# A change to a kernel

A Trainium2 kernel in raw Bass. Each change is traced through the code before it is run; then its result is given, and at the end why.

## The inputs

The reference program's inputs, by name, type and shape:

~~~text
x: float32 [32, 128, 256]
ctx_1024: float32 [32, 128, 256]
g_xattn: float32 [1]
g_ffn: float32 [1]
L0_ffn_routing_W: float32 [8, 256]
L0_ffn_expert_bias: float32 [8]
L0_ffn_sW1: float32 [256, 128]
L0_ffn_sb1: float32 [128]
L0_ffn_sW2: float32 [128, 256]
L0_ffn_sb2: float32 [256]
L0_ffn_rW1: float32 [8, 256, 128]
L0_ffn_rb1: float32 [8, 128]
L0_ffn_rW2: float32 [8, 128, 256]
L0_ffn_rb2: float32 [8, 256]
~~~

## The kernel

This version passes the check below. Parts that the changes do not touch are left out, as marked.

~~~python
from contextlib import ExitStack
import concourse.bass as bass
from concourse import mybir
ALU = mybir.AluOpType
ACT = mybir.ActivationFunctionType
AX = mybir.AxisListType
F32 = mybir.dt.float32
F16 = mybir.dt.float16
BF16 = mybir.dt.bfloat16
I32 = mybir.dt.int32
P = 128
BIG = 1e30
LN_EPS = 1e-5
QB = 4
LAG = 2
RING = 4
SEG = 16
ROWS = 4
CH = 4
def build_kernel(nc, x, ctx_in, g_xattn, g_ffn, routing_W, expert_bias, sW1, sb1, sW2, sb2,
                 rW1, rb1, rW2, rb2, out):
    B, S, DM = x.shape
    E, H = rW1.shape[0], rW1.shape[2]
    NE = E + 1
    NB = 6 * E + 3
    KT = DM // P
    NCH = B // CH
    W = S // QB
    LANES = P // (QB * QB)
    T = S + LAG * (QB - 1)
    TOK = CH * S
    assert S == P and B == QB * LANES and H == P and DM == 2 * P and W == 32
    shift = [[(l - LANES * k) % 32 for l in range(32)] for k in range(QB)]
    ctx = ExitStack()
    with ctx:
        def sb(name, shape, dt=F32):
            return ctx.enter_context(nc.sbuf_tensor(name, shape, dt))
        def sem(name):
            return ctx.enter_context(nc.semaphore(name))
        xt = sb("xt", [P, B, DM])
        ct = sb("ct", [P, B, DM])
        w1 = sb("w1", [P, 2, KT, NE, H], F16)
        w2 = sb("w2", [P, 2, NE, DM], F16)
        b1row = sb("b1row", [NE, H])
        b1 = sb("b1", [P, NE])
        b2 = sb("b2", [NE, DM])
        rw = sb("rw", [E, DM])
# ... lines 48 to 50 left out
        norm = sb("norm", [P, 5])
# ... lines 52 to 80 left out
        XT = 2 * CH * DM
# ... lines 82 to 89 left out
        BO = 2 * KT * NE * H + 2 * SEG * W
# ... lines 91 to 100 left out
        FW = (T + 1) * W // 2
        DL = arenaF[:, 0:FW].bitcast(F16)
        LF = arenaF[:, FW:2 * FW].bitcast(F16)
# ... lines 104 to 114 left out
        HO = CH * DM + TOK
# ... lines 116 to 124 left out
        R = sb("R", [P, RING, W + 1])
        M = sb("M", [P, RING, W + 1])
# ... lines 127 to 134 left out
        VH = sb("VH", [P, S + 1])
# ... lines 136 to 161 left out
        bank = [ctx.enter_context(nc.psum_tensor(f"bank{i}", [P, 512], F32)) for i in range(8)]
# ... lines 163 to 165 left out
        w_in, passed = sem("w_in"), sem("passed")
# ... lines 167 to 181 left out
        bulk, turned, cand_r, dV_r, tab_ps, tab_r, spread_r = (sem(n) for n in (
            "bulk", "turned", "cand_r", "dV_r", "tab_ps", "tab_r", "spread_r"))
        b_part, b_in = sem("b_part"), sem("b_in")
        zero_r, above_r, relu_r, part_r = (sem(n) for n in ("zero_r", "above_r", "relu_r", "part_r"))
        walk = sem("walk")
        vT, vTc, low_r = sem("vT"), sem("vTc"), sem("low_r")
        mask_r, al, x1_r, st2, mv2, ve, rs2, xn2_r, x2_ps, x2_r = (sem(n) for n in (
            "mask_r", "al", "x1_r", "st2", "mv2", "ve", "rs2", "xn2_r", "x2_ps", "x2_r"))
        lg_ps, lg_r, spa, spb, pw, rt, cfT_ps, cfT_r = (sem(n) for n in (
            "lg_ps", "lg_r", "spa", "spb", "pw", "rt", "cfT_ps", "cfT_r"))
        h_ps, h_r, cb_ps, hs_r, y_e, y_r, o_r, o_out = (sem(n) for n in (
            "h_ps", "h_r", "cb_ps", "hs_r", "y_e", "y_r", "o_r", "o_out"))
        dist = nc.dram_tensor("dist", (B, S, S), F32, kind="Internal").ap()
        block = ctx.enter_context(nc.Block())
        x_v = x.rearrange("b s d -> s b d")
        c_v = ctx_in.rearrange("b s d -> s b d")
        o_v = out.rearrange("b s d -> s b d")
        N_W = 12
        pXT = [bank[k][:, 0:DM] for k in range(2)]
        pCT = [bank[2 + k][:, 0:DM] for k in range(2)]
        pAB = [bank[CH + k][:, 0:S] for k in range(CH)]
        pPrep = bank[3]
        pSum = bank[2][:, 0:4]
        pCsum = bank[2][:, 8:8 + NCH]
        pTab = [bank[4 + k][:, :].rearrange("p (q w) -> p q w", q=QB) for k in range(4)]
        BEFORE = 10
        NTAB = S // ROWS
        NSEG = S // SEG
        TAIL = NSEG * SEG
        CUT = 3 * S // 4
        PARTS = [(CUT - 32 * (n + 1), CUT - 32 * n) for n in range(3)]
        pE = [bank[k // 2][:, DM * (k % 2):DM * (k % 2) + DM] for k in range(CH)]
        pLg = bank[0][:, DM:DM + CH * E].rearrange("p (k e) -> p k e", e=E)
        pX = [bank[k][:, :].bitcast(F16).rearrange("p (k i n) -> p k i n", k=2, n=S) for k in range(2)]
        pC = bank[1][0:NB, 0:TOK // 2].bitcast(BF16)
        pH = [bank[2][:, :], bank[3][:, :]]
        pCb = [bank[4][:, :], bank[7][:, :]]
        pY = [bank[5 + k // 2][:, DM * (k % 2):DM * (k % 2) + DM] for k in range(CH)]
        def col(tile, c, k):
            return tile[:, bass.ds(CH * c + k, 1)] if not isinstance(c, int) else tile[:, CH * c + k:CH * c + k + 1]
        def row(tile, c, k):
            if isinstance(c, int):
                return tile[:, CH * c + k, :]
            return tile[:, bass.ds(CH * c + k, 1), :].rearrange("p a n -> p (a n)")
        def hbuf(par, s):
            return (par + s) % 2
        def schedule(eng, front, ffn):
            for part in front(0, 0):
                part()
            ffn(0, 0, front(1, 1))
            with eng.Fori(0, NCH // 2 - 2) as n:
                ffn(2 * n + 1, 1, front(2 * n + 2, 0))
                ffn(2 * n + 2, 0, front(2 * n + 3, 1))
            ffn(NCH - 3, 1, front(NCH - 2, 0))
            ffn(NCH - 2, 0, front(NCH - 1, 1))
            ffn(NCH - 1, 1, [])
        def first_chunk(c):
            return isinstance(c, int) and c == 0
        def fetch(eng, c, blocks):
            eng.wait_ge(spilled[c], 16)
            for q in blocks:
                lane = 32 * (CH * c // LANES) + LANES * q + CH * c % LANES
                eng.dma_start(Dall[lane:lane + CH, 1:W + 1, LAG * q:LAG * q + S],
                              dist[CH * c:CH * c + CH, W * q:W * q + W, :]).then_inc(dall, 16)
        @block.sync
        def _(sync):
            def load(c):
                if c >= 2:
                    sync.wait_ge(x_in[c % 2], 16 * (c // 2))
                sync.dma_start(xt[:, CH * c:CH * c + CH, :], x_v[:, CH * c:CH * c + CH, :]).then_inc(x_in[c % 2], 16)
                sync.dma_start(ct[:, CH * c:CH * c + CH, :], c_v[:, CH * c:CH * c + CH, :]).then_inc(c_in[c], 16)
            def spill(c):
                sync.wait_ge(dst_r, CH * c + 2 * CH)
                sync.dma_start(dist[CH * c:CH * c + CH].rearrange("b w s -> w b s"),
                               Dst[:, CH * c:CH * c + CH, :]).then_inc(spilled[c], 16)
# ... lines 257 to 267 left out
            for r, part in enumerate((0, 0, 0, 1, 2, 1)):
                sync.dma_start(bias[E * r:E * r + E, :], b2part[0:E, part, :]).then_inc(b_in, 16)
            for part in range(3):
                sync.dma_start(bias[6 * E + part:6 * E + part + 1, :], b2part[E:NE, part, :]).then_inc(b_in, 16)
            with sync.Fori(0, NCH - 1) as c:
                sync.wait_ge(o_r, CH * c + 2 * CH)
# ... lines 274 to 279 left out
        def _(pool):
# ... lines 281 to 288 left out
            def root_of(c):
                pool.wait_ge(stats, 2 * CH * c + 2 * CH)
                nc.gpsimd.tensor_scalar(var2[:, c % 2, :], mv[:, c % 2, :, 1], LN_EPS, None, ALU.add).then_inc(ve, 1)
                pool.wait_ge(ve, c + 1)
                nc.gpsimd.tensor_tensor(rstd2[:, c % 2, :], var2[:, c % 2, :], neghalf[:, :], ALU.pow).then_inc(rs2, 1)
            def squares(c):
                r = c % 2
                for k in range(CH):
                    pool.wait_ge(sqh_r, CH * c + k + 1)
                    nc.gpsimd.tensor_tensor(sqs[:, r, k, :], sq[:, r, k, 0:P], sq[:, r, k, P:DM], ALU.add).then_inc(sq_r, 1)
            root_of(0)
            root_of(1)
# ... lines 301 to 319 left out
            for k in range(3):
                pool.wait_ge(lane_c, 3 + k)
                nc.gpsimd.affine_select(out=sel3[:, :, :], in_=sel3[:, :, :], compare_op=ALU.not_equal, fill=1.0,
                                        base=-E * k, pattern=[[-1, E], [0, P]],
                                        channel_multiplier=1).then_inc(lane_c if k < 2 else consts, 1)
            pool.wait_ge(dall, 16 * NCH * QB)
            pool.dma_start(w1f[:, :, E, :], sW1.rearrange("(k p) h -> p k h", p=P)).then_inc(w_in, 16)
            for k in range(KT):
                pool.dma_start(w1f[:, k, 0:E, :],
                               rW1[:, P * k:P * k + P, :].rearrange("e p h -> p e h")).then_inc(w_in, 16)
            pool.dma_start(w2fv[:, E, :], sW2).then_inc(w_in, 16)
            pool.dma_start(w2fv[:, 0:E, :], rW2.rearrange("e h d -> h e d")).then_inc(w_in, 16)
            pool.dma_start(b1row[0:E, :], rb1).then_inc(w_in, 16)
            pool.dma_start(b1row[E:NE, :], sb1.rearrange("(a h) -> a h", a=1)).then_inc(w_in, 16)
            pool.dma_start(b2[0:E, :], rb2).then_inc(w_in, 16)
            pool.dma_start(b2[E:NE, :], sb2.rearrange("(a h) -> a h", a=1)).then_inc(w_in, 16)
            pool.dma_start(rw[:, :], routing_W).then_inc(w_in, 16)
            pool.dma_start(ebias[:, :],
                           expert_bias.rearrange("(a e) -> a e", a=1).to_broadcast([P, E])).then_inc(w_in, 16)
            pool.dma_start(gates[:, 0:1], g_xattn.rearrange("(a e) -> a e", a=1).to_broadcast([P, 1])).then_inc(w_in, 16)
            pool.dma_start(gates[:, 1:2], g_ffn.rearrange("(a e) -> a e", a=1).to_broadcast([P, 1])).then_inc(w_in, 16)
            count = [0]
            def own(ins):
                ins.then_inc(own_r, 1)
                count[0] += 1
                pool.wait_ge(own_r, count[0])
# ... lines 346 to 351 left out
            own(nc.gpsimd.tensor_tensor(wscale[:, 0:3], wsum[:, 0:3], neghalf[:, 0:3], ALU.pow))
            nc.gpsimd.tensor_scalar(wscale[:, 0:3], wscale[:, 0:3], 16384.0, None, ALU.mult).then_inc(wscale_r, 1)
            own(nc.gpsimd.tensor_tensor(norm[:, :], wsum[:, :], half[:, 0:5], ALU.pow))
            own(nc.gpsimd.tensor_scalar(bound[:, :], norm[:, 0:2], float(DM) ** 0.5, None, ALU.mult))
# ... lines 356 to 376 left out
            for n in range(NSEG):
                here = slice(W * SEG * n, W * SEG * (n + 1))
                pool.wait_ge(turned, 2 * n + 1)
                nc.gpsimd.tensor_tensor(cand[:, here], cand[:, here], iotaJ[:, here], ALU.add).then_inc(cand_r, 1)
                pool.wait_ge(turned, 2 * n + 2)
                pool.wait_ge(cand_r, 2 * n + 1)
                nc.gpsimd.tensor_tensor(cand[:, here], cand[:, here], turnedLF[:, n % 2, :], ALU.add).then_inc(cand_r, 1)
            pool.wait_ge(costs, T + 1)
            nc.gpsimd.memset(V2[:, 0:CUT, 0:1], 0.0).then_inc(zero_r, 1)
            pool.wait_ge(bulk, BEFORE)
            def above(n):
                lo, hi = PARTS[n]
                nc.gpsimd.tensor_tensor(candv[:, lo:hi, :], candv[:, lo:hi, :],
                                        left[:, 0, lo:hi].unsqueeze(2).to_broadcast([P, hi - lo, W]),
                                        ALU.subtract).then_inc(above_r, 1)
            def increments(n):
                lo, hi = PARTS[n]
                pool.wait_ge(zero_r, 1)
                pool.wait_ge(relu_r, n + 1)
                nc.gpsimd.tensor_tensor(dVv[:, lo:hi, :], V2[:, lo:hi, 1:W + 1], V2[:, lo:hi, 0:W],
                                        ALU.subtract).then_inc(part_r, 1)
            above(0)
            above(1)
            increments(0)
            above(2)
            increments(1)
            increments(2)
            for c in range(NCH):
                pool.wait_ge(cth_r, 2 * c + 2)
                nc.gpsimd.tensor_tensor(cts[:, CH * c:CH * c + CH, DM:2 * DM], ctmp[:, c % 2, :, :],
                                        cts[:, CH * c:CH * c + CH, 0:DM], ALU.subtract).then_inc(ctl_r, 1)
            pool.wait_ge(vTc, 2)
            for c in range(NCH):
                for k in range(CH):
                    nc.gpsimd.tensor_scalar(row(lowm, c, k), iotaS[:, :], col(loC, c, k), None,
                                            ALU.is_lt).then_inc(low_r, 1)
                pool.wait_ge(mv2, CH * c + CH)
                nc.gpsimd.tensor_scalar(var2[:, 0, :], mv[:, 0, :, 1], LN_EPS, None, ALU.add).then_inc(ve, 1)
                pool.wait_ge(ve, NCH + c + 1)
                nc.gpsimd.tensor_tensor(rstd2[:, 0, :], var2[:, 0, :], neghalf[:, :], ALU.pow).then_inc(rs2, 1)
                for k in range(CH):
                    pool.wait_ge(hi_r, CH * c + k + 1)
                    nc.gpsimd.tensor_tensor(xn2l[:, k, :], xn2[:, k, :], xn2h[:, k, :], ALU.subtract).then_inc(lo_r, 1)
                pool.wait_ge(chosen, c + 1)
                nc.gpsimd.tensor_tensor(root[:, :, :], m1[:, :, :], half[:, 0:2 * CH].rearrange("p (a k) -> p a k", a=2),
                                        ALU.pow).then_inc(pw, 1)
        @block.scalar
        def _(act):
            nc.scalar.preload_act_table_set("sqrt_and_others")
            def evacuate(c, par):
                for k in range(CH):
                    act.wait_ge(xnT_ps, CH * c + k + 1)
                    nc.scalar.mul(xnT[:, par, k, :], pXT[k % 2], -2.0).then_inc(xnT_r, 1)
                    act.wait_ge(cT_ps, CH * c + k + 1)
                    nc.scalar.activation(sq[:, par, k, :], pCT[k % 2], ACT.Square).then_inc(sqh_r, 1)
                    nc.scalar.copy(cT[:, par, k, :], pCT[k % 2]).then_inc(cT_r, 1)
            def roots(c):
                for k in range(CH):
                    act.wait_ge(d2_r, CH * c + k + 1 + CH)
                    nc.scalar.activation(row(Dst, c, k), d2[:, k, :], ACT.Sqrt).then_inc(dst_r, 1)
# ... lines 437 to 439 left out
                for r in range(2):
                    evacuate(2 * n + r + 2, r)
                    roots(2 * n + r)
            roots(NCH - 2)
            roots(NCH - 1)
            fetch(act, NCH - 1, range(1, QB, 2))
            nc.scalar.preload_act_table_set("silu_and_others")
            for c in range(NCH):
                if c >= 2:
                    act.wait_ge(csum_r, c - 1)
                nc.scalar.activation(w1s[:, CH * DM * (c % 2):CH * DM * (c % 2 + 1)],
                                     ct[:, CH * c:CH * c + CH, :].rearrange("p k d -> p (k d)"), ACT.Square,
                                     accum_out=csum[:, c:c + 1]).then_inc(csum_r, 1)
            act.wait_ge(csum_ps, 1)
            nc.scalar.activation(cjunk[:, :], pCsum, ACT.Identity, accum_out=ctot[:, 0:1]).then_inc(csum_r, 1)
            act.wait_ge(w_in, 16 * 13)
            nc.scalar.activation(w1s, arenaT[:, 0:KT * NE * H], ACT.Square, accum_out=wsum[:, 0:1]).then_inc(wsum_r, 1)
            act.wait_ge(prep_T, 1)
            nc.scalar.copy(rwF[:, :, :], pPrep[:, 0:KT * E].rearrange("p (k e) -> p k e", e=E)).then_inc(rwF_r, 1)
            nc.scalar.copy(b1[:, :], pPrep[:, 32:32 + NE]).then_inc(rwF_r, 1)
            act.wait_ge(rwF_r, 2)
            nc.scalar.activation(wjunk[:, :], b1[:, :], ACT.Square, accum_out=wsum[:, 3:4]).then_inc(wsum_r, 1)
            act.wait_ge(wsum_r, 2)
            nc.scalar.activation(wjunk[:, 0:E], ebias[:, :], ACT.Square, accum_out=wsum[:, 4:5]).then_inc(wsum_r, 1)
            nc.scalar.activation(w1s, w2f, ACT.Square, accum_out=wsum[:, 2:3]).then_inc(wsum_r, 1)
            act.wait_ge(wsum_r, 4)
            nc.scalar.activation(w1s[:, 0:KT * E], rwF[:, :, :].rearrange("p k e -> p (k e)"), ACT.Square,
                                 accum_out=wsum[:, 1:2]).then_inc(wsum_r, 1)
            act.wait_ge(prep_T, 2)
            nc.scalar.copy(wsum[:, 0:4], pSum).then_inc(wsum_r, 1)
            act.wait_ge(wscale_r, 1)
# ... lines 471 to 480 left out
            def front(c, par):
                def turn():
                    for h in range(2):
                        act.wait_ge(x2_ps, 2 * c + h + 1)
                        nc.scalar.copy(x2T[:, par, :, 2 * S * h:2 * S * h + 2 * S].rearrange("p i (k n) -> p k i n", k=2),
                                       pX[h]).then_inc(x2_r, 1)
                def softplus():
                    nc.scalar.preload_act_table_set("natural_log_exp_and_others")
                    act.wait_ge(lg_r, 2 * c + 2)
                    nc.scalar.activation(ex[:, :, :], mag[:, :, :], ACT.Exp, scale=-1.0).then_inc(spa, 1)
                    act.wait_ge(spa, 2 * c + 1)
                    nc.scalar.activation(ln[:, :, :], ex[:, :, :], ACT.Ln, bias=1.0).then_inc(spa, 1)
                    nc.scalar.preload_act_table_set("silu_and_others")
                def high_halves():
                    for k in range(CH):
                        act.wait_ge(xn2_r, CH * c + k + 1)
                        nc.scalar.copy(xn2h[:, k, :], xn2[:, k, :]).then_inc(hi_r, 1)
                return [None, None, None, high_halves, turn, softplus, None, None, None]
# ... lines 499 to 512 left out
            def ffn(c, par, parts):
                for s in range(NE):
                    if s >= 1:
                        high(c, par, s - 1)
                    elif not first_chunk(c):
                        high(c - 1, 1 - par, NE - 1)
                    act.wait_ge(h_ps, NE * c + s + 1)
                    if s == 2:
                        act.wait_ge(hl_r, NE * c + 1)
                    elif s > 2:
                        act.wait_ge(hs_r, E * c + s - 1)
                    elif not first_chunk(c):
                        act.wait_ge(hs_r, E * c + s)
                    nc.scalar.activation(hid[:, hbuf(par, s), :], pH[hbuf(par, s)], ACT.Silu,
                                         bias=b1[:, (s - 1) % NE:(s - 1) % NE + 1], scale=wback[:, 0:1]).then_inc(h_r, 1)
                    if s == 0:
                        act.wait_ge(cfT_ps, c + 1)
                        nc.scalar.copy(cfT[:, par, :], pC).then_inc(cfT_r, 1)
                    if parts:
                        parts[s]()
            act.wait_ge(norms, 1)
            for part in range(3):
                if part:
                    act.wait_ge(b_part, 2 * part)
                nc.scalar.copy(b2part[:, part, :], b2rest if part else b2[:, :]).then_inc(b_part, 1)
            for q in range(QB):
                nc.scalar.copy(spreadM[:, q, :].rearrange("p (g a b) -> p g a b", g=QB, a=QB),
                               ident[:, :].rearrange("p (g a b) -> p g a b", g=QB, a=QB)[:, :, q:q + 1, :]
                               .to_broadcast([P, QB, QB, LANES])).then_inc(spread_r, 1)
            for n in range(NSEG):
                here = slice(W * SEG * n, W * SEG * (n + 1))
                act.wait_ge(flag, SEG * (n + 1) + 1)
                nc.scalar.mul(cand[:, here], DL[:, here], -0.75).then_inc(turned, 1)
                if n >= 2:
                    act.wait_ge(cand_r, 2 * n - 2)
                nc.scalar.mul(turnedLF[:, n % 2, :], LF[:, W * (SEG * n + 1):W * (SEG * (n + 1) + 1)],
                              -1000.0).then_inc(turned, 1)
            act.wait_ge(w_split, 7)
            act.wait_ge(b_in, 16 * 9)
            act.wait_ge(cand_r, 2 * NSEG)
            for n in range(NTAB):
                i = S - ROWS * (n + 1)
                if n in (4, 8, 12):
                    lo, hi = PARTS[n // 4 - 1]
                    act.wait_ge(above_r, n // 4)
                    nc.scalar.activation(V2[:, lo:hi, 1:W + 1], candv[:, lo:hi, :], ACT.Relu).then_inc(relu_r, 1)
                act.wait_ge(tab_ps, n + 1)
                nc.scalar.copy(table[:, i:i + ROWS, :].rearrange("p i (q w) -> p q i w", q=QB),
                               pTab[n % 4].rearrange("p q (i w) -> p q i w", i=ROWS)).then_inc(tab_r, 1)
            for c in range(NCH):
                if c >= 2:
                    act.wait_ge(ctl_r, c - 1)
                here = ct[:, CH * c:CH * c + CH, :]
                nc.scalar.mul(ctmp[:, c % 2, :, :], here, wscale[:, 3:4]).then_inc(cth_r, 1)
# ... lines 567 to 573 left out
        def _(pe):
            pe.wait_ge(consts, 3)
            def turn_chunk(c):
                pe.wait_ge(c_in[c], 16)
                for k in range(CH):
                    pe.wait_ge(xn_r, CH * c + k + 1)
                    pe.wait_ge(xnT_r, CH * c + k + 1)
                    nc.tensor.transpose(pXT[k % 2][:, 0:P], xn[:, c % 2, k, 0:P], ident[:, :])
                    nc.tensor.transpose(pXT[k % 2][:, P:DM], xn[:, c % 2, k, P:DM], ident[:, :]).then_inc(xnT_ps, 1)
                    pe.wait_ge(cT_r, CH * c + k + 1)
                    nc.tensor.transpose(pCT[k % 2][:, 0:P], row(ct, c, k)[:, 0:P], ident[:, :])
                    nc.tensor.transpose(pCT[k % 2][:, P:DM], row(ct, c, k)[:, P:DM], ident[:, :]).then_inc(cT_ps, 1)
            def square_distances(c):
                for k in range(CH):
                    pe.wait_ge(xnT_r, CH * c + k + 1 + 2)
                    pe.wait_ge(cT_r, CH * c + k + 1 + 2)
                    pe.wait_ge(d2_r, CH * c + k + 1)
                    for i in range(KT):
                        nc.tensor.matmul(pAB[k], xnT[:, c % 2, k, P * i:P * i + P], cT[:, c % 2, k, P * i:P * i + P],
                                         start=(i == 0), stop=False)
                    pe.wait_ge(sq_r, CH * c + k + 1)
                    mm = nc.tensor.matmul(pAB[k], ones[:, :], sqs[:, c % 2, k, :], start=False, stop=True)
                    mm.then_inc(ab_r, 1)
            turn_chunk(0)
            for c in range(NCH):
                if c + 1 < NCH:
                    turn_chunk(c + 1)
                square_distances(c)
            pe.wait_ge(csum_r, NCH)
            nc.tensor.matmul(pCsum, ones[:, :], csum[:, :], start=True, stop=True).then_inc(csum_ps, 1)
            pe.wait_ge(w_in, 16 * 13)
            for k in range(KT):
                nc.tensor.transpose(pPrep[:, E * k:E * k + E], rw[:, P * k:P * k + P], ident[0:E, 0:E])
            nc.tensor.transpose(pPrep[:, 32:32 + NE], b1row[:, :], ident[0:NE, 0:NE]).then_inc(prep_T, 1)
            pe.wait_ge(wsum_r, 5)
            nc.tensor.matmul(pSum, ones[:, :], wsum[:, 0:4], start=True, stop=True).then_inc(prep_T, 1)
            pe.wait_ge(spread_r, QB)
            for n in range(NTAB):
                i = S - ROWS * (n + 1)
                pe.wait_ge(dV_r, 2)
                if i < CUT:
                    pe.wait_ge(part_r, sum(i < hi for lo, hi in PARTS))
                if n >= 4:
                    pe.wait_ge(tab_r, n - 3)
                for q in range(QB):
                    first = W * (i + LAG * q)
                    mm = nc.tensor.matmul(pTab[n % 4][:, q, :], spreadM[:, q, :], dV[:, first:first + ROWS * W],
                                          start=True, stop=True)
                mm.then_inc(tab_ps, 1)
            pe.wait_ge(walk, S + 1)
            nc.tensor.transpose(pPrep[:, 0:P], VH[:, 1:S + 1], ident[:, :])
            nc.tensor.transpose(pPrep[:, P:2 * P], VH[:, 0:S], ident[:, :]).then_inc(vT, 1)
            def products(o, lhsT, rhs):
                for i in range(KT):
                    nc.tensor.matmul(o, lhsT(0, i), rhs(0, i), start=(i == 0), stop=False)
                    nc.tensor.matmul(o, lhsT(0, i), rhs(1, i), start=False, stop=False)
                    mm = nc.tensor.matmul(o, lhsT(1, i), rhs(0, i), start=False, stop=(i == KT - 1))
                return mm
            def front(c, par):
                def align(k):
                    pe.wait_ge(mask_r, CH * c + k + 1)
                    if k == CH // 2:
                        pe.wait_ge(cfT_r, c + 1)
                    both = row(cts, c, k)
                    nc.tensor.matmul(pE[k], mask[:, k, :], both[:, 0:DM], start=True, stop=False)
                    nc.tensor.matmul(pE[k], mask[:, k, :], both[:, DM:2 * DM], start=False, stop=True).then_inc(al, 1)
                def turn():
                    for k in range(CH):
                        pe.wait_ge(lo_r, CH * c + k + 1)
                        for i, part in enumerate((xn2h, xn2l)):
                            for n in range(KT):
                                mm = nc.tensor.transpose(pX[k // 2][:, k % 2, KT * i + n, :], part[:, k, P * n:P * n + P], identh[:, :])
                        if k % 2:
                            mm.then_inc(x2_ps, 1)
                def logits():
                    pe.wait_ge(x2_r, 2 * c + 2)
                    for k in range(CH):
                        mm = products(pLg[:, k, :], lambda half, i: x2T[:, par, KT * half + i, S * k:S * k + S],
                                 lambda half, i: rwT[:, half, i, :])
                    mm.then_inc(lg_ps, 1)
                return [lambda: (align(0), align(1)), lambda: (align(2), align(3)), None, None, turn, logits,
                        None, None, None]
            def gates_T(c):
                pe.wait_ge(rt, 4 * c + 4)
                pe.sem_inc(passed, 1)
                for k in range(CH):
                    mm = nc.tensor.transpose(pC[:, S * k:S * k + S], cf[:, k, :], identb[:, :])
                mm.then_inc(cfT_ps, 1)
            def second(c, par, s):
                if s == 0:
                    pe.wait_ge(o_r, CH * c + CH)
                    for k in range(CH):
                        nc.tensor.matmul(pY[k], cfT[:, par, S * k:S * k + S], bias[:, :],
                                         start=(k % 2 == 0), stop=False, skip_group_check=True)
                pe.wait_ge(hl_r, NE * c + s + 1)
                for k in range(CH):
                    for a, b in ((0, 0), (0, 1), (1, 0)):
                        mm = nc.tensor.matmul(pY[k], halves[:, s % 3, a, S * k:S * k + S], w2[:, b, (s - 1) % NE, :],
                                              start=False, stop=(s == NE - 1 and a == 1), skip_group_check=True)
                    if s == NE - 1:
                        mm.then_inc(y_r, 1)
                if s < NE - 1:
                    mm.then_inc(y_e, 1)
            def ffn(c, par, parts):
                for s in range(NE):
                    pe.wait_ge(h_r, NE * c + s + 1)
                    if s == 0:
                        pe.wait_ge(x2_r, 2 * c + 2)
                    mm = products(pH[hbuf(par, s)], lambda half, i: w1[:, half, i, (s - 1) % NE, :],
                                  lambda half, i: x2T[:, par, KT * half + i, :])
                    mm.then_inc(h_ps, 1)
                    if s >= 1:
                        if s == 1:
                            pe.wait_ge(cfT_r, c + 2)
                        if s >= 2 or not first_chunk(c):
                            pe.wait_ge(hs_r, E * c + s - 1)
                        nc.tensor.matmul(pCb[(s - 1) % 2], sel3[:, s - 1, :], cfT[0:3 * E, par, :],
                                         start=True, stop=True).then_inc(cb_ps, 1)
                    if s >= 2:
                        second(c, par, s - 2)
                    elif not first_chunk(c):
                        second(c - 1, 1 - par, NE + s - 2)
                    if s == 0:
                        gates_T(c)
                    if parts:
                        parts[s]()
            pe.wait_ge(vTc, 2)
            pe.wait_ge(w_split, 9)
            pe.wait_ge(b_in, 16 * 9)
            pe.wait_ge(ctl_r, NCH)
            schedule(pe, lambda c, par: [f or (lambda: None) for f in front(c, par)], ffn)
            second(NCH - 1, 1, NE - 2)
            second(NCH - 1, 1, NE - 1)
        @block.vector
        def _(dve):
            def hold():
                dve.sem_inc(passed, 1)
            for s_, n_ in ((xnT_r, 2), (cT_r, 2), (dst_r, CH), (d2_r, CH), (h_r, 2), (hs_r, 1),
                           (o_r, CH), (cfT_r, 1), (mins, 1)):
                dve.sem_inc(s_, n_)
            dve.sem_inc(o_out, 16)
            dve.wait_ge(consts, 3)
            nc.vector.tensor_scalar(qidx[:, :], pidx[:, :], 32 - LANES, None, ALU.bitwise_and).then_inc(dstep, 1)
            dve.wait_ge(dstep, 1)
            nc.vector.tensor_copy(qf[:, :], qidx[:, :]).then_inc(dstep, 1)
            dve.wait_ge(dstep, 2)
            nc.vector.tensor_scalar(edgeD[:, :], qf[:, :], 0.0, BIG, ALU.is_equal, ALU.mult).then_inc(dstep, 1)
            nc.vector.tensor_scalar(edgeR[:, :], qf[:, :], 0.0, BIG, ALU.not_equal, ALU.mult).then_inc(dstep, 1)
            nc.vector.tensor_scalar(base[:, :], qf[:, :], (W - 2.0 * S * LAG) / LANES, None, ALU.mult).then_inc(dstep, 1)
            nc.vector.memset(R[:, :, :], BIG).then_inc(dstep, 1)
            nc.vector.memset(M[:, :, :], BIG).then_inc(dstep, 1)
# ... lines 725 to 730 left out
            dve.wait_ge(dstep, 13)
            nc.vector.tensor_scalar(isE[:, :], pf[:, :], float(E), None, ALU.is_equal).then_inc(dstep, 1)
            nc.vector.tensor_scalar(notE[:, :], pf[:, :], float(E), None, ALU.not_equal).then_inc(dstep, 1)
            nc.vector.tensor_copy(R[:, RING - 1, 0:1], edgeR[:, :]).then_inc(dstep, 1)
            nc.vector.memset(VH[:, S:S + 1], S - 1.0).then_inc(dstep, 1)
            def measure(c, par):
                dve.wait_ge(x_in[par], 8 * (c - par) + 16)
                hold()
                for k in range(CH):
                    nc.vector.bn_stats(st[:, k, :], row(xt, c, k)).then_inc(stats, 1)
                dve.wait_ge(stats, 2 * CH * c + CH)
                hold()
                for k in range(CH):
                    nc.vector.bn_aggr(mv[:, par, k, :], st[:, k, :]).then_inc(stats, 1)
# ... lines 745 to 757 left out
            def guard(c):
                dve.wait_ge(bbs, 2 * c + 2)
                for k in range(CH):
                    dve.wait_ge(ab_r, CH * c + k + 1)
                    dve.wait_ge(dst_r, CH * c + k + 1)
                    nc.vector.tensor_scalar(d2[:, k, :], pAB[k], col(bb, c, k), 0.0, ALU.add,
                                            ALU.max).then_inc(d2_r, 1)
# ... lines 765 to 767 left out
            nc.vector.tensor_scalar(Dall[:, 0, :], Dall[:, 0, :], 0.0, edgeD[:, 0:1], ALU.mult,
                                    ALU.add).then_inc(dall_init, 1)
            measure(1, 1)
            normalise(1, 1)
# ... lines 772 to 783 left out
            dve.wait_ge(consts, 13)
            nc.vector.tensor_scalar(iotaJ, iotaJ, base[:, 0:1], None, ALU.add).then_inc(dstep, 1)
            dve.wait_ge(dall, 16 * NCH * QB)
            dve.wait_ge(dstep, 18)
            dve.sem_inc(costs, 1)
            nc.vector.tensor_tensor(DL[:, 0:W], R[:, RING - 1, 0:W], R[:, RING - 1, 1:W + 1], ALU.is_le).then_inc(flag, 1)
            def diagonal_flags(m):
                two = slice(2 * (m % 2), 2 * (m % 2) + 2)
                nc.vector.tensor_tensor(DL[:, W * (2 * m + 1):W * (2 * m + 3)].rearrange("p (t w) -> p t w", w=W),
                                        R[:, two, 0:W], R[:, two, 1:W + 1], ALU.is_le).then_inc(flag, 1)
            def left_flags(m):
                two = slice(2 * (m % 2), 2 * (m % 2) + 2)
                nc.vector.tensor_tensor(LF[:, W * (2 * m + 1):W * (2 * m + 3)].rearrange("p (t w) -> p t w", w=W),
                                        R[:, two, 0:W], M[:, two, 1:W + 1], ALU.is_lt).then_inc(flag, 1)
            for t in range(T):
# ... lines 799 to 805 left out
                nc.vector.tensor_tensor_scan(R[:, cur, :], M[:, cur, :], Dall[:, :, t], BIG, ALU.min,
                                             ALU.add).then_inc(costs, 1)
                if t % 2 and t >= 3:
                    dve.wait_ge(flag, t)
# ... lines 810 to 813 left out
            DONE = W * SEG * (NSEG - 1)
            dve.wait_ge(cand_r, 2 * NSEG - 2)
            nc.vector.tensor_tensor_scan(cand[:, 0:DONE], cand[:, 0:DONE], cand[:, 0:DONE], 0.0, ALU.max,
                                         ALU.max).then_inc(bulk, 1)
            dve.wait_ge(w_split, 9)
            dve.wait_ge(flag, T + 1)
            nc.vector.scalar_tensor_tensor(out=cand[:, W * TAIL:], in0=DL[:, W * TAIL:W * T], scalar=-0.75,
                                           in1=iotaJ[:, W * TAIL:], op0=ALU.mult, op1=ALU.add).then_inc(bulk, 1)
            dve.wait_ge(bulk, 2)
            nc.vector.scalar_tensor_tensor(out=cand[:, W * TAIL:], in0=LF[:, W * (TAIL + 1):W * (T + 1)], scalar=-1000.0,
                                           in1=cand[:, W * TAIL:], op0=ALU.mult, op1=ALU.add).then_inc(bulk, 1)
            dve.wait_ge(cand_r, 2 * NSEG)
            dve.wait_ge(bulk, 3)
            nc.vector.tensor_tensor_scan(cand[:, DONE:], cand[:, DONE:], cand[:, DONE:], 0.0, ALU.max,
# ... lines 828 to 834 left out
            dve.wait_ge(bulk, 8)
            nc.vector.tensor_tensor(left[:, 0, 0:CUT], left[:, 0, 0:CUT], left[:, 2, 0:CUT], ALU.max).then_inc(bulk, 1)
            nc.vector.tensor_tensor(V2[:, CUT:T, 0], left[:, 0, CUT:T], left[:, 2, CUT:T], ALU.max).then_inc(bulk, 1)
            dve.wait_ge(bulk, BEFORE)
            nc.vector.tensor_tensor(V2[:, CUT:T, 1:W + 1], candv[:, CUT:T, :],
                                    V2[:, CUT:T, 0:1].to_broadcast([P, T - CUT, W]), ALU.max).then_inc(dV_r, 1)
            dve.wait_ge(dV_r, 1)
            nc.vector.tensor_tensor(dVv[:, CUT:T, :], V2[:, CUT:T, 1:W + 1], V2[:, CUT:T, 0:W],
                                    ALU.subtract).then_inc(dV_r, 1)
            dve.sem_inc(walk, 1)
            READY = {1: 1, ROWS + 1: 2, 2 * ROWS + 1: 4, 4 * ROWS + 1: 8, 8 * ROWS + 1: 16, 16 * ROWS + 1: 24,
# ... lines 846 to 861 left out
            LINKS = 18
            def masks(c):
                for k in range(CH):
                    dve.wait_ge(low_r, CH * c + k + 1)
                    nc.vector.scalar_tensor_tensor(out=mask[:, k, :], in0=iotaS[:, :], scalar=col(hiC, c, k),
                                                   in1=row(lowm, c, k), op0=ALU.is_le,
                                                   op1=ALU.subtract).then_inc(mask_r, 1)
            def front(c, par):
                done = [0]
                def link(ins):
                    ins.then_inc(chain, 1)
                    done[0] += 1
                    dve.wait_ge(chain, LINKS * c + done[0])
                def add(k0):
                    dve.wait_ge(al, CH * c + k0 + 2)
                    two = xt[:, bass.ds(CH * c + k0, 2), :]
                    nc.vector.scalar_tensor_tensor(out=two, in0=bank[k0 // 2][:, :].rearrange("p (k d) -> p k d", k=2),
                                                   scalar=outg[:, 0:1], in1=two, op0=ALU.mult,
                                                   op1=ALU.add).then_inc(x1_r, 1)
                    dve.wait_ge(x1_r, 2 * c + k0 // 2 + 1)
                    hold()
                    for k in (k0, k0 + 1):
                        nc.vector.bn_stats(st[:, k, :], row(xt, c, k)).then_inc(st2, 1)
                def moments():
                    dve.wait_ge(st2, CH * c + CH)
                    hold()
                    for k in range(CH):
                        nc.vector.bn_aggr(mv[:, 0, k, :], st[:, k, :]).then_inc(mv2, 1)
                def norm():
                    dve.wait_ge(mv2, CH * c + CH)
                    dve.wait_ge(rs2, NCH + c + 1)
                    for k in range(CH):
                        nc.vector.tensor_scalar(xn2[:, k, :], row(xt, c, k), mv[:, 0, k, 0:1], rstd2[:, 0, k:k + 1],
                                                ALU.subtract, ALU.mult).then_inc(xn2_r, 1)
                def logit():
                    dve.wait_ge(lg_ps, c + 1)
                    nc.vector.scalar_tensor_tensor(out=lg[:, :, :], in0=pLg, scalar=wback[:, 1:2],
                                                   in1=ebias[:, :].unsqueeze(1).to_broadcast([P, CH, E]),
                                                   op0=ALU.mult, op1=ALU.add).then_inc(lg_r, 1)
                    dve.wait_ge(lg_r, 2 * c + 1)
                    nc.vector.scalar_tensor_tensor(out=mag[:, :, :], in0=lg[:, :, :], scalar=-1.0, in1=lg[:, :, :],
                                                   op0=ALU.mult, op1=ALU.max).then_inc(lg_r, 1)
                def soft():
                    dve.wait_ge(spa, 2 * c + 1)
                    link(nc.vector.tensor_scalar(usum[:, :, :], ex[:, :, :], 1.0, None, ALU.add))
                    link(nc.vector.scalar_tensor_tensor(out=uerr[:, :, :], in0=usum[:, :, :], scalar=1.0,
                                                        in1=ex[:, :, :], op0=ALU.subtract, op1=ALU.subtract))
                    dve.wait_ge(spa, 2 * c + 2)
                    link(nc.vector.tensor_tensor(ln[:, :, :], ln[:, :, :], uerr[:, :, :], ALU.subtract))
                    nc.vector.scalar_tensor_tensor(out=sp[:, :, :], in0=lg[:, :, :], scalar=0.0, in1=ln[:, :, :],
                                                   op0=ALU.max, op1=ALU.add).then_inc(spb, 1)
                def top(v, hot, n):
                    link(nc.vector.tensor_reduce(m1[:, n, :], v[:, :, :], AX.X, ALU.max))
                    link(nc.vector.tensor_tensor(eq[:, :, :], v[:, :, :], m1[:, n, :].unsqueeze(2).to_broadcast([P, CH, E]),
                                                 ALU.is_equal))
                    link(nc.vector.tensor_tensor(eq[:, :, :], eq[:, :, :], rank[:, :, :], ALU.mult))
                    link(nc.vector.tensor_reduce(i1[:, :], eq[:, :, :], AX.X, ALU.max))
                    link(nc.vector.tensor_tensor(hot[:, :, :], rank[:, :, :],
                                                 i1[:, :].unsqueeze(2).to_broadcast([P, CH, E]), ALU.is_equal))
                def first_choice():
                    dve.wait_ge(spb, c + 1)
                    top(sp, oh, 0)
                    link(nc.vector.scalar_tensor_tensor(out=a2[:, :, :], in0=oh[:, :, :], scalar=-BIG,
                                                        in1=sp[:, :, :], op0=ALU.mult, op1=ALU.add))
                def second_choice():
                    top(a2, oh2, 1)
                    dve.sem_inc(chosen, 1)
                def gating():
                    dve.wait_ge(pw, c + 1)
                    for n, hot in enumerate((oh, oh2)):
                        link(nc.vector.scalar_tensor_tensor(out=hot[:, :, :], in0=hot[:, :, :], scalar=hscale[:, 0:1],
                                                            in1=root[:, n, :].unsqueeze(2).to_broadcast([P, CH, E]),
                                                            op0=ALU.mult, op1=ALU.mult))
                    nc.vector.tensor_tensor(gate[:, :, :], oh[:, :, :], oh2[:, :, :], ALU.add).then_inc(rt, 1)
                    dve.wait_ge(rt, 4 * c + 1)
                    nc.vector.tensor_copy(cfb[:, :, 2:5, :],
                                          gate[:, :, :].unsqueeze(2).to_broadcast([P, CH, 3, E])).then_inc(rt, 1)
                    dve.wait_ge(rt, 4 * c + 2)
                    link(nc.vector.tensor_tensor(res[:, :, :], gate[:, :, :], cfb[:, :, 2, :], ALU.subtract))
                    nc.vector.tensor_copy(cfb[:, :, 1:6:4, :],
                                          res[:, :, :].unsqueeze(2).to_broadcast([P, CH, 2, E])).then_inc(rt, 1)
                    dve.wait_ge(rt, 4 * c + 3)
                    link(nc.vector.tensor_tensor(res[:, :, :], res[:, :, :], cfb[:, :, 1, :], ALU.subtract))
                    nc.vector.tensor_copy(cfb[:, :, 0, :], res[:, :, :]).then_inc(rt, 1)
                    assert done[0] == LINKS
                def next_masks():
                    if not isinstance(c, int) or c + 1 < NCH:
                        masks(c + 1)
                return [lambda: add(0), lambda: (add(2), moments()), norm, None, None,
                        lambda: (logit(), soft(), first_choice()), second_choice, gating, next_masks]
            def low(c, par, s):
                dve.wait_ge(hi2_r, NE * c + s + 1)
                if s == 0:
                    nc.vector.scalar_tensor_tensor(out=halves[:, 0, 1, :], in0=hid[:, par, :], scalar=hscale[:, 0:1],
                                                   in1=halves[:, 0, 0, :], op0=ALU.mult,
                                                   op1=ALU.subtract).then_inc(hl_r, 1)
                else:
                    nc.vector.tensor_tensor(halves[:, s % 3, 1, :], hsc[:, (s - 1) % 2, :], halves[:, s % 3, 0, :],
                                            ALU.subtract).then_inc(hl_r, 1)
            def results(c):
                dve.wait_ge(o_out, 16 * c + 16)
                for k in range(0, CH, 2):
                    dve.wait_ge(y_r, CH * c + k + 2)
                    nc.vector.scalar_tensor_tensor(out=ot[:, k:k + 2, :],
                                                   in0=bank[5 + k // 2][:, :].rearrange("p (k d) -> p k d", k=2),
                                                   scalar=outg[:, 1:2], in1=xt[:, bass.ds(CH * c + k, 2), :],
                                                   op0=ALU.mult, op1=ALU.add).then_inc(o_r, 2)
            def ffn(c, par, parts):
                for s in range(NE):
# ... lines 971 to 993 left out
_INS = ['x', 'ctx_1024', 'g_xattn', 'g_ffn', 'L0_ffn_routing_W', 'L0_ffn_expert_bias', 'L0_ffn_sW1', 'L0_ffn_sb1',
        'L0_ffn_sW2', 'L0_ffn_sb2', 'L0_ffn_rW1', 'L0_ffn_rb1', 'L0_ffn_rW2', 'L0_ffn_rb2']
def kernel(**inputs):
# ... lines 997 to 1002 left out
    for name in _INS:
        a = _np.ascontiguousarray(inputs[name])
        arrays[f"in_{name}"] = a
        args.append(nc.dram_tensor(f"in_{name}", a.shape, _mybir.dt.from_np(a.dtype), kind="ExternalInput").ap())
    o = nc.dram_tensor("out_0", inputs["x"].shape, _mybir.dt.float32, kind="ExternalOutput").ap()
# ... lines 1008 to 1011 left out
~~~

## The check

Each version is built for the chip and then run in the instruction-level simulator with its race detector on. The run must end, and the outputs must be finite and agree with the reference within bounds. A version can fail by a data race, a semaphore race, a deadlock, NaN or inf, wrong values, a read of memory that it has not written, or a refusal by the build. The simulator fills memory that was never written with NaN and refuses most reads of bytes that still belong to an earlier tile.

## Change 1, to the kernel above

~~~diff
--- before.py
+++ after.py
@@ -29,6 +29,14 @@
     LANES = P // (QB * QB)
     T = S + LAG * (QB - 1)
     TOK = CH * S
+    NSEG = S // SEG
+    TAIL = NSEG * SEG
+    NTAB = S // ROWS
+    CUT = 3 * S // 4
+    PARTS = [(CUT - W * (n + 1), CUT - W * n) for n in range(CUT // W)]
+    BEFORE = 10
+    W_LOADS = 13
+    B_LOADS = 9
     assert S == P and B == QB * LANES and H == P and DM == 2 * P and W == 32
     shift = [[(l - LANES * k) % 32 for l in range(32)] for k in range(QB)]
     ctx = ExitStack()
@@ -196,7 +204,6 @@
         x_v = x.rearrange("b s d -> s b d")
         c_v = ctx_in.rearrange("b s d -> s b d")
         o_v = out.rearrange("b s d -> s b d")
-        N_W = 12
         pXT = [bank[k][:, 0:DM] for k in range(2)]
         pCT = [bank[2 + k][:, 0:DM] for k in range(2)]
         pAB = [bank[CH + k][:, 0:S] for k in range(CH)]
@@ -204,12 +211,6 @@
         pSum = bank[2][:, 0:4]
         pCsum = bank[2][:, 8:8 + NCH]
         pTab = [bank[4 + k][:, :].rearrange("p (q w) -> p q w", q=QB) for k in range(4)]
-        BEFORE = 10
-        NTAB = S // ROWS
-        NSEG = S // SEG
-        TAIL = NSEG * SEG
-        CUT = 3 * S // 4
-        PARTS = [(CUT - 32 * (n + 1), CUT - 32 * n) for n in range(3)]
         pE = [bank[k // 2][:, DM * (k % 2):DM * (k % 2) + DM] for k in range(CH)]
         pLg = bank[0][:, DM:DM + CH * E].rearrange("p (k e) -> p k e", e=E)
         pX = [bank[k][:, :].bitcast(F16).rearrange("p (k i n) -> p k i n", k=2, n=S) for k in range(2)]
@@ -406,10 +407,12 @@
                 nc.gpsimd.tensor_tensor(cts[:, CH * c:CH * c + CH, DM:2 * DM], ctmp[:, c % 2, :, :],
                                         cts[:, CH * c:CH * c + CH, 0:DM], ALU.subtract).then_inc(ctl_r, 1)
             pool.wait_ge(vTc, 2)
-            for c in range(NCH):
+            def below(c):
                 for k in range(CH):
                     nc.gpsimd.tensor_scalar(row(lowm, c, k), iotaS[:, :], col(loC, c, k), None,
                                             ALU.is_lt).then_inc(low_r, 1)
+            below(0)
+            for c in range(NCH):
                 pool.wait_ge(mv2, CH * c + CH)
                 nc.gpsimd.tensor_scalar(var2[:, 0, :], mv[:, 0, :, 1], LN_EPS, None, ALU.add).then_inc(ve, 1)
                 pool.wait_ge(ve, NCH + c + 1)
@@ -417,6 +420,8 @@
                 for k in range(CH):
                     pool.wait_ge(hi_r, CH * c + k + 1)
                     nc.gpsimd.tensor_tensor(xn2l[:, k, :], xn2[:, k, :], xn2h[:, k, :], ALU.subtract).then_inc(lo_r, 1)
+                if c + 1 < NCH:
+                    below(c + 1)
                 pool.wait_ge(chosen, c + 1)
                 nc.gpsimd.tensor_tensor(root[:, :, :], m1[:, :, :], half[:, 0:2 * CH].rearrange("p (a k) -> p a k", a=2),
                                         ALU.pow).then_inc(pw, 1)
@@ -452,7 +457,7 @@
                                      accum_out=csum[:, c:c + 1]).then_inc(csum_r, 1)
             act.wait_ge(csum_ps, 1)
             nc.scalar.activation(cjunk[:, :], pCsum, ACT.Identity, accum_out=ctot[:, 0:1]).then_inc(csum_r, 1)
-            act.wait_ge(w_in, 16 * 13)
+            act.wait_ge(w_in, 16 * W_LOADS)
             nc.scalar.activation(w1s, arenaT[:, 0:KT * NE * H], ACT.Square, accum_out=wsum[:, 0:1]).then_inc(wsum_r, 1)
             act.wait_ge(prep_T, 1)
             nc.scalar.copy(rwF[:, :, :], pPrep[:, 0:KT * E].rearrange("p (k e) -> p k e", e=E)).then_inc(rwF_r, 1)
@@ -525,7 +530,7 @@
                         act.wait_ge(hs_r, E * c + s)
                     nc.scalar.activation(hid[:, hbuf(par, s), :], pH[hbuf(par, s)], ACT.Silu,
                                          bias=b1[:, (s - 1) % NE:(s - 1) % NE + 1], scale=wback[:, 0:1]).then_inc(h_r, 1)
-                    if s == 0:
+                    if s == (1 if first_chunk(c) else 0):
                         act.wait_ge(cfT_ps, c + 1)
                         nc.scalar.copy(cfT[:, par, :], pC).then_inc(cfT_r, 1)
                     if parts:
@@ -548,7 +553,7 @@
                 nc.scalar.mul(turnedLF[:, n % 2, :], LF[:, W * (SEG * n + 1):W * (SEG * (n + 1) + 1)],
                               -1000.0).then_inc(turned, 1)
             act.wait_ge(w_split, 7)
-            act.wait_ge(b_in, 16 * 9)
+            act.wait_ge(b_in, 16 * B_LOADS)
             act.wait_ge(cand_r, 2 * NSEG)
             for n in range(NTAB):
                 i = S - ROWS * (n + 1)
@@ -601,7 +606,7 @@
                 square_distances(c)
             pe.wait_ge(csum_r, NCH)
             nc.tensor.matmul(pCsum, ones[:, :], csum[:, :], start=True, stop=True).then_inc(csum_ps, 1)
-            pe.wait_ge(w_in, 16 * 13)
+            pe.wait_ge(w_in, 16 * W_LOADS)
             for k in range(KT):
                 nc.tensor.transpose(pPrep[:, E * k:E * k + E], rw[:, P * k:P * k + P], ident[0:E, 0:E])
             nc.tensor.transpose(pPrep[:, 32:32 + NE], b1row[:, :], ident[0:NE, 0:NE]).then_inc(prep_T, 1)
@@ -632,6 +637,8 @@
             def front(c, par):
                 def align(k):
                     pe.wait_ge(mask_r, CH * c + k + 1)
+                    if k == 0 and not first_chunk(c):
+                        pe.wait_ge(lg_r, 2 * c - 1)
                     if k == CH // 2:
                         pe.wait_ge(cfT_r, c + 1)
                     both = row(cts, c, k)
@@ -684,6 +691,8 @@
                     mm.then_inc(h_ps, 1)
                     if s >= 1:
                         if s == 1:
+                            if first_chunk(c):
+                                gates_T(c)
                             pe.wait_ge(cfT_r, c + 2)
                         if s >= 2 or not first_chunk(c):
                             pe.wait_ge(hs_r, E * c + s - 1)
@@ -693,13 +702,13 @@
                         second(c, par, s - 2)
                     elif not first_chunk(c):
                         second(c - 1, 1 - par, NE + s - 2)
-                    if s == 0:
+                    if s == 0 and not first_chunk(c):
                         gates_T(c)
                     if parts:
                         parts[s]()
             pe.wait_ge(vTc, 2)
             pe.wait_ge(w_split, 9)
-            pe.wait_ge(b_in, 16 * 9)
+            pe.wait_ge(b_in, 16 * B_LOADS)
             pe.wait_ge(ctl_r, NCH)
             schedule(pe, lambda c, par: [f or (lambda: None) for f in front(c, par)], ffn)
             second(NCH - 1, 1, NE - 2)
@@ -947,8 +956,8 @@
                 def next_masks():
                     if not isinstance(c, int) or c + 1 < NCH:
                         masks(c + 1)
-                return [lambda: add(0), lambda: (add(2), moments()), norm, None, None,
-                        lambda: (logit(), soft(), first_choice()), second_choice, gating, next_masks]
+                return [lambda: add(0), lambda: (add(2), moments()), norm, None, next_masks,
+                        lambda: (logit(), soft(), first_choice()), second_choice, gating, None]
             def low(c, par, s):
                 dve.wait_ge(hi2_r, NE * c + s + 1)
                 if s == 0:
~~~

### Trace

1. The diff, hunk by hunk.
   - `NSEG`, `TAIL`, `NTAB`, `CUT`, `PARTS`, `BEFORE` move up; `W_LOADS = 13` and `B_LOADS = 9` are new; `N_W` goes.
   - Pool: the `lowm` compares become `below(c)`, with chunk 0 before the loop and chunk c+1 between the `lo_r` loop and the `chosen` wait (`low_r`).
   - Activation: waits use the new names; the `cfT` copy of chunk 0 moves from s=0 to s=1 (`cfT_ps`, `cfT_r`, bank 1).
   - Tensor: `align(0)` gains a wait on `lg_r`; `gates_T(0)` moves from s=0 to s=1 (`rt`, `passed`, `cfT_ps`, bank 1).
   - Vector: `next_masks` moves from part 8 to part 4 (`mask`, `mask_r`, `low_r`).

2. Constants. The assert gives W=32 and S=128, so CUT=96 and `CUT // W` = 3. PARTS is (64,96), (32,64), (0,32), as before. The loads on `w_in` are 1 for sW1, KT=2 for rW1, 2 for w2, 2 for b1row, 2 for b2, then rw, ebias and two gates, which total 13. The loads on `b_in` are 6+3=9. `N_W` appears in no printed use. S, QB, SEG, ROWS and W are all bound before the new lines, so this closes.

3. Pool order. With LANES=8, B=32 and NCH=8. `row(lowm, c, k)` addresses row 4c+k, so every chunk has its own rows and an early `below(c + 1)` does not overwrite rows that `masks(c)` still reads. The inputs `loC` and `iotaS` are covered by `pool.wait_ge(vTc, 2)`, which still precedes `below(0)`. The allocation of `lowm` is left out. The counts are unchanged: `below(0)` gives `low_r` 1..4, `below(1)` gives 5..8 and `below(7)` gives 29..32. Only Pool increments it, in the same order of k. For c=7 the guard skips the call. The neighbours write `xn2l` and `root`, which are different names.

4. Can the early `masks(c+1)` overwrite `mask` while the array still reads it for chunk c? `mask[:, k, :]` is single-buffered. Vector runs `add(0)` with `dve.wait_ge(al, CH * c + k0 + 2)` and `add(2)` with `al >= 4c+4` in parts 0 and 1. `al` is incremented on the second matmul of each k, and the Trainium skill's tensor engine page states that matmuls start and complete in program order. At 4c+4 all eight reads are over, and part 4 comes later. Closed by the `al` wait in `add(2)`.

5. Does `masks(c+1)` at part 4 wait in a cycle?
   - Chunk 0: Vector waits for `low_r >= 5..8` from `below(1)`. Pool reaches that after `hi_r >= 1..4`, which Activation gives in part 3 from `xn2_r`, which Vector gave in part 2. Pool's earlier waits, `mv2 >= 4` and `ve >= 9`, are met by part 1 and by Pool itself. No link returns to Vector part 4.
   - Middle trip: front(c+1) runs inside `ffn(c)`, so part 4 sits in Vector step 4 and needs Activation's part 3 at s=3. That needs `h_ps >= 9c+4` and `hs_r >= 8c+2`, plus whatever `high(c, par, 2)` waits on (left out), and Vector's own ffn body is left out too.
   - A bound comes from part 5: `logit` waits for `lg_ps`, which the array gives in its part 5 after `second(c, par, 3)` has waited for `hl_r >= 9c+4`. Vector has therefore issued `low(3)` and its predecessors before part 5 of step 5. By the same spacing `low(2)` precedes part 4 of step 4, and it needed `high(2)`. Activation can then finish s=3.
   - Pool must also have left iteration c. That needs `chosen >= c+1`, issued in the previous chunk's part 6. Closed.
   - Last trip: front(7) skips masks by `c + 1 < NCH`. In the loop n is 0 and 1, so dynamic c is at most 5 and `masks(6)` exists; front(6) then issues `masks(7)`.

6. With masks earlier, can `align` of the next chunk write bank 0 before `logit` has read it? `pE[1]` is bank 0 columns 256..511, and `pLg` starts at column 256. Earlier `mask_r` came after gating. Now `mask_r >= 5` can hold before `logit(0)`. The new `pe.wait_ge(lg_r, 2 * c - 1)` is for k=0, before the write of `pE[0]`, and `pE[1]` follows in the same queue. For c=1 it waits for 1, and the first increment is on the `scalar_tensor_tensor` that reads `pLg`. For c=5 it waits for 9, which is 2·4+1: `logit(4)`. For c=7 it waits for 13. The second increment of each chunk follows `dve.wait_ge(lg_r, 2 * c + 1)`, so 2c-1 can only mean the PSUM read of chunk c-1. Other readers of bank 0 in `front` are `pX[0]`, whose copy is covered by `pe.wait_ge(x2_r, 2 * c + 2)` in `logits`, and `add(0)`, which precedes `logit` on Vector and whose completion Vector awaits through `x1_r`. No unordered pair remains in the bank.

7. Does the `lg_r` wait close a cycle? In `ffn(0)` at s=0 the array waits for `logit(0)`, which needs only `lg_ps` from front(0), already issued. In later chunks `logit(c)` ran in Vector step 5 of `ffn(c-1)`, needing nothing from `ffn(c)`. It ends at once.

8. `gates_T(0)` at s=1. The array's order in s=0 is: `h_r >= 1` (preset to 2), `x2_r >= 2`, products into bank 2, `h_ps`=1, then align(0) and align(1) of chunk 1 into bank 0. At s=1: `h_r >= 2`, products into bank 3, `h_ps`=2, `gates_T(0)` with `rt >= 4`, four transposes into bank 1, `cfT_ps`=1, then `cfT_r >= 2`. Activation at s=1 runs `high(0, 0, 0)`, waits for `h_ps >= 2`, which is already incremented before `gates_T`, activates, waits for `cfT_ps >= 1`, and copies, so `cfT_r`=2. The array continues. Could `high(0,0,0)` need something behind `cfT_r`? Its body is left out; its input is `hid` of s=0, which the s=0 activation has written, and the matching `low` for s=0 uses `hid` and `hscale` with no `pCb`. The printed lines show no such need.

9. Does `rt >= 4` depend on the array's s=1? Gating of chunk 0 is part 7 of front(0) on Vector, run wholly before `ffn(0)`. It waits for `pw >= 1`, which Pool gives after `chosen >= 1`; the new `below(1)` before that has no wait. No cycle.

10. Bank 1 at chunk 0. `pC` overlaps `pE[2]` and `pX[1]`. `add(2)` of chunk 0 read `pE[2..3]` before `rt` reached 4, and `x2_r >= 2` covers the copy of `pX[1]`. The next writer is align(2) of chunk 1 in parts[1], after `pe.wait_ge(cfT_r, c + 2)` and its own `cfT_r >= 2`. The first reader of `cfT`, the `pCb[0]` matmul at s=1, stands after the same wait, and `second(0)` at s=2 is later. For other chunks both conditions are false on both engines, so copy and transpose stay at s=0 together; a loop index makes `first_chunk` false on both sides.

11. Vector's list still holds nine entries with None at 3 and 8. Part 4 used to be None, so the list form was already mixed; how None is called there is left out. Operands are unchanged, so no new legality question arises.

12. Weighing. The riskiest new access is the chunk-1 `align` write into bank 0, now free of gating; `pe.wait_ge(lg_r, 2 * c - 1)` orders it after the read of `pLg`. Second is the wait chain of masks at part 4, which closes through `hi_r` and `lo_r`. What remains is the left-out body of `high` and the allocation of `lowm`. The forecast is a pass.

Verdict before the run: it passes the check (chance of passing: 88 in 100).

### Result

The version passed the check.

## Why change 1 passed

A near version failed with a data race:

~~~text
PsumBankConflict: PSUM bank conflict (core 0): DVE READ(bank0) and the earlier PE WRITE(bank0) both use PSUM bank 0, partitions 0-31, and nothing orders them: the earlier instruction is PE instruction #417 and engine DVE is only synchronized with PE instructions through #407.
Prior Instruction I-2319 :  PE Matmult out=[dt.float32@bank0_set+256:[[512, 128], [1, 256]]] in=[dt.float16@ct_set+2816:[[16384, 128], [1, 256]], dt.float16@arenaD_set+7296:[[8844, 128], [1, 128]]] start_tensor_calc=False stop_tensor_calc=True tile_size=(128, 128) tile_position=(0, 0)  update:S[al]++1
[cut]
~~~

From that version to this one:

~~~diff
--- before.py
+++ after.py
@@ -638,4 +638,6 @@
                 def align(k):
                     pe.wait_ge(mask_r, CH * c + k + 1)
+                    if k == 0 and not first_chunk(c):
+                        pe.wait_ge(lg_r, 2 * c - 1)
                     if k == CH // 2:
                         pe.wait_ge(cfT_r, c + 1)
~~~

The easiest break is bank 0 at the hand-over from chunk 0 to chunk 1. `pLg` begins at column `DM`, and so does `pE[1]`. In the version before change 1, two things put `align(1)` of chunk 1 behind `logit(0)`: `gates_T(0)` at s=0 with `pe.wait_ge(rt, 4 * c + 4)`, and `next_masks` after `gating`. Change 1 moves both. What remains ahead on the tensor queue is products and `mask_r`, which Vector now raises before `logit`.

The added `pe.wait_ge(lg_r, 2 * c - 1)` restores the order. For c=1 it waits for 1, an increment carried by the instruction that reads `pLg`. In later chunks `gates_T(c)` still stands before `parts[0]`, so its `rt` wait orders the same pair anyway.

The near version lacks only those two lines. Its message names a write at `bank0_set+256` from `ct_set+2816`. Since 2816 = 5·512+256, this is the second half of row 5: chunk 1, k=1, second matmul. The message does not name the Vector instruction; it is likely `logit(0)`. Six products plus four `align` matmuls also span #407 to #417. The rule is in the message and in the Trainium skill's PSUM page: two engines may not touch one bank and quadrant unordered.

On a chip. No chip run of this version is shown, and a pass in the simulator leaves that open.

The trace in hindsight. The forecast was right, and step 6 decided it, on the pair the near run points to.

Step 7 is too narrow: "needs only `lg_ps` from front(0)". On Vector, `logit(0)` now also stands behind `masks(1)`, which waits for `low_r` 5 to 8; by step 5 those rest on front(0) alone (its `align` matmuls feed `add` and so `xn2_r`) and need nothing from the array's `ffn(0)`, so the conclusion holds. The other counts recompute: 13 loads, 9 loads, waits of 1, 9 and 13.

Step 5's "By the same spacing" leans on the left-out Vector `ffn` and `high`; step 8 leans on `high`. The pass settles both deadlock doubts for the simulator. Step 6 did not note that for later chunks `gates_T(c)` already gives the order.

To carry over. When a wait or a producer of masks is moved earlier or later to gain overlap, check which PSUM bank pairs it ordered by accident, especially in a peeled first chunk, and find the explicit wait that now orders the reader before the next matmul write.
